# A change to a kernel

A Trainium2 kernel in raw Bass. Each change is traced through the code before it is run; then its result is given, and at the end why.

## The inputs

From the reference program:

~~~python
kernel_name = 'mk_metaformer_d4_conv_nchw256_r4_406051'
~~~

The reference program's inputs, by name, type and shape:

~~~text
x: float32 [8, 64, 16, 16]
L0_conv_Wq: float32 [64, 64]
L0_conv_bq: float32 [64]
L0_conv_Wk: float32 [64, 64]
L0_conv_bk: float32 [64]
L0_conv_Wv: float32 [128, 64]
L0_conv_bv: float32 [128]
L0_conv_Wf: float32 [64, 64]
L0_conv_bf: float32 [64]
L0_conv_bn_gamma: float32 [64]
L0_conv_bn_beta: float32 [64]
L0_conv_bn_mean: float32 [64]
L0_conv_bn_var: float32 [64]
L0_ffn_router_w: float32 [8, 64]
L0_ffn_w1: float32 [8, 64, 64]
L0_ffn_b1: float32 [8, 64]
L0_ffn_w2: float32 [8, 64, 64]
L0_ffn_b2: float32 [8, 64]
L1_conv_qkv_w: float32 [192, 64]
L1_conv_qkv_b: float32 [192]
L1_conv_fc_w: float32 [4, 4]
L1_conv_fc_b: float32 [4]
L1_conv_ln_g: float32 [16]
L1_conv_ln_b: float32 [16]
L1_conv_proj_w: float32 [64, 64]
L1_conv_proj_b: float32 [64]
L1_ffn_gate_w: float32 [64, 16]
L1_ffn_gate_b: float32 [16]
L1_ffn_w1: float32 [16, 64, 128]
L1_ffn_w2: float32 [16, 64, 128]
L1_ffn_w3: float32 [16, 128, 64]
L2_conv_phi_w: float32 [24, 256]
L2_conv_phi_b: float32 [24]
L2_conv_rms_w: float32 [256]
L2_conv_alpha_pre: float32 [1]
L2_conv_alpha_post: float32 [1]
L2_conv_alpha_res: float32 [1]
L2_conv_conv_w: float32 [64, 64, 3, 3]
L2_conv_conv_b: float32 [64]
L2_ffn_router_w: float32 [8, 64]
L2_ffn_w1: float32 [8, 64, 64]
L2_ffn_b1: float32 [8, 64]
L2_ffn_w2: float32 [8, 64, 64]
L2_ffn_b2: float32 [8, 64]
L3_conv_codebook: float32 [256, 64]
L3_ffn_gate_w: float32 [64, 8]
L3_ffn_gate_b: float32 [8]
L3_ffn_W1: float32 [8, 64, 128]
L3_ffn_b1: float32 [8, 128]
L3_ffn_W2: float32 [8, 128, 64]
L3_ffn_b2: float32 [8, 64]
~~~

## The kernel

This version passes the check below. Parts that the changes do not touch are left out, as marked.

~~~python
import concourse.bass as bass
from concourse import mybir
from contextlib import ExitStack
B, C, H, W = 8, 64, 16, 16
P = 128
NT = B * H * W // P
HALF = NT // 2
NPIX = H * W
DILS = (1, 2, 4, 8)
PADX = 8
CODES = 256
EPS_C, EPS_T = 1e-6, 1e-5
MOE = [dict(E=8, D2=64, act="gelu", skip=True, norm=True, swiglu=False),
       dict(E=16, D2=128, act="silu", skip=False, norm=True, swiglu=True),
       dict(E=8, D2=64, act="gelu", skip=True, norm=True, swiglu=False),
       dict(E=8, D2=128, act="gelu", skip=False, norm=False, swiglu=False)]
PACKS = {
    "c0": [("wqkv", P, 256), ("xT", P, NT * C), ("bqkv", P, 256), ("ident", P, P), ("headmask", P, 128),
           ("headmean", P, P), ("blockmask", P, 16)],
    "c1": [("xR", P, NT * C), ("wf", P, 64), ("bf", P, 64), ("bng", P, 64), ("bnb", P, 64),
           ("bnm", P, 64), ("bnv", P, 64)],
    "r": [("rw0", P, 8), ("rw1", P, 16), ("rw2", P, 8), ("rw3", P, 8), ("gb1", P, 16), ("gb3", P, 8),
# ... lines 23 to 33 left out
STAGED = ("m0", "m1", "m2", "m3")
WSCALE = 64.0
CSCALE = 16.0
SPLIT = [("c0", "wqkv"), ("r", "rw0"), ("m0", "w1_0"), ("m0", "w2_0"), ("l1", "qkvw"), ("r", "rw1"), ("m1", "w1_1"),
         ("m1", "wu_1"), ("m1", "w2_1"), ("l2", "convw"), ("r", "rw2"), ("m2", "w1_2"), ("m2", "w2_2"), ("l2", "cbT"),
         ("r", "rw3"), ("m3", "w1_3"), ("m3", "w2_3")]
HALF_PACK = [("identh", P, P), ("rowshift", P, 3 * P), ("sel0", 16, 4 * P), ("sel1", 32, 16 * P), ("sel3", 16, 8 * P)]
def pack_columns(spec):
    at, where = 0, {}
    for name, rows, cols in spec:
        where[name] = (at, rows, cols)
        at += cols
    return where, at
def metaformer(nc: bass.Bass, dram, codebook, out):
    fp32, fp16, i32, u32 = mybir.dt.float32, mybir.dt.float16, mybir.dt.int32, mybir.dt.uint32
    ALU = mybir.AluOpType
    ACT = mybir.ActivationFunctionType
    AX = mybir.AxisListType.X
    ctx = ExitStack()
    with ctx:
        def sb(name, shape, dt=fp32):
            return ctx.enter_context(nc.sbuf_tensor(name, shape, dt))
        def sem(name):
            return ctx.enter_context(nc.semaphore(name))
        packs, K = {}, {}
        kvx_mem = sb("kvx_mem", [P, 3 * (NT + 2 * PADX) * 2 * C])
# ... lines 60 to 73 left out
        WH, WL = {}, {}
# ... lines 75 to 78 left out
        res = sb("res", [P, NT, C])
        base = sb("base", [P, NT, C])
        xn = sb("xn", [P, NT, C])
        xt = sb("xt", [P, NT, 2, C], fp16)
        xs = sb("xs", [P, NT * P], fp16)
        bst = sb("bst", [P, NT, 6])
        mv = sb("mv", [P, NT, 2])
        veps = sb("veps", [P, 64])
        rstd = sb("rstd", [P, 64])
        seed = sb("seed", [P, 64], i32)
        qkv = kvx_mem[:, 0:NT * 256].rearrange("p (t c) -> p t c", c=256)
        big = sb("big", [P, 2 * 2304])
# ... lines 91 to 117 left out
        fq = qC[:, :, :].rearrange("p i (t c) -> p (i t) c", c=C)
        stack = kvx_mem[:, 0:3 * NT * P // 2].bitcast(fp16).rearrange("p (r x t) -> p r x t", r=3, t=P)
        probe = sb("probe", [1, 2])
        zrow = sb("zrow", [1, 512], fp16)
        xsum = sb("xsum", [P, 64])
        pooled = sb("pooled", [P, 64])
        pooledT = sb("pooledT", [64, P])
        phig = sb("phig", [64, 24, 4])
        phis = sb("phis", [64, 24])
        co = sb("co", [P, 24])
        hx = sb("hx", [P, 24])
        rs4 = sb("rs4", [P, 4])
        sc = sb("sc", [P, 8])
        cbs = sb("cbs", [P, 64])
        cc, cb2 = kvx_mem[:, 0:CODES], kvx_mem[:, CODES:2 * CODES]
        zc = kvx_mem[:, 512:1024].rearrange("p (a c) -> p a c", a=2)
        nd = kvx_mem[:, 1024:1536].rearrange("p (a c) -> p a c", a=2)
        mx8 = sb("mx8", [P, NT, 8])
        ix8 = sb("ix8", [P, NT, 8], u32)
        zz = sb("zz", [P, NT])
        zq = kvx_mem[:, 2048:2048 + NT * C].rearrange("p (t c) -> p t c", c=C)
        rl = sb("rl", [P, NT, 16])
        rp = sb("rp", [P, NT, 16])
        rk = sb("rk", [P, NT, 16])
        o1 = sb("o1", [P, NT, 16])
        o2 = sb("o2", [P, NT, 16])
        rm = [sb(f"rm{i}", [P, NT]) for i in range(6)]
        c2 = sb("c2", [P, NT, 32], fp16)
        cT = sb("cT", [32, NT * P], fp16)
        b2s = sb("b2s", [16, 2, 64], fp16)
        b2f = sb("b2f", [16, 64])
        DEPTH = 8
        HIGH_LAG, LOW_LAG, LAG = 2, 3, 5
# ... lines 151 to 155 left out
        u = big[:, 0:ring].rearrange("p (a c) -> p a c", a=DEPTH)
        bank = [ctx.enter_context(nc.psum_tensor(f"bank{i}", [P, 512], fp32)) for i in range(8)]
        loaded = {pk: sem("loaded_" + pk) for pk in packs}
        S = {n: sem(n) for n in (
            "vec_step src_ready high_ready low_ready halves_T chan_act chan_vec wsplit_high wsplit "
            "consts_set qkv_out qkv_in sq_ready qk_normed q_T q_chan kv_out kv_sq "
            "kvn_out heads_ready gate_out gmax_ready gexp_ready gated wf_in wf_out "
            "logits_out sub_ready exp_ready comb_ready comb_T comb_act comb_vec b2_ready "
            "h_out act_out branch_in cb_out weighted unit_high unit_low_vec unit_low_pool second_out acc_in "
            "kv1_out kv1_in shift_out shift_in att_sub att_exp stk_ready mix_set mix_out pb_out pbias_in "
            "cent_ready fsq_ready proj_out "
            "pads_set stack_T stack_act xsum_ready pool_out phis_ready poolT_in co_out cz_ready "
            "ce_ready conv_out cb_sq zz_ready zc_ready dot_out dot_in idx_ready gathered vqdone stored").split()}
        block = ctx.enter_context(nc.Block())
        chunks = 4
        SPL = ["ln0", "ln1", "ln2", "stk", "fln", "ln3", "ln4", "ln5", "ln6", "ln7"]
        TRN = [x for x in SPL if x != "ln4"]
        units = [m["E"] * m["D2"] // P for m in MOE]
        first_unit = [chunks * sum(units[:m]) for m in range(4)]
        def tiles(h, i, k):
            return slice(2 * i + h, 2 * (i + k) + h - 1, 2)
        def low_on_pool(m, k):
            return MOE[m]["swiglu"] or k % 2 == 1
        def lows(m, k, pool):
            before = sum(low_on_pool(a, b) == pool for a in range(m) for b in range(chunks * units[a]))
            return before + sum(low_on_pool(m, b) == pool for b in range(k + 1))
        AFTER_MOE = ("ln2", "ln4", "ln6")
        @block.sync
        def _(sp):
            for pk in ("c0", "r", "m1", "l2", "m3"):
                sp.dma_start(packs[pk], dram[pk]).then_inc(loaded[pk], 16)
            for c in range(chunks):
                sp.wait_ge(S["acc_in"], 3 * chunks + c + 1)
                t = slice(4 * c, 4 * c + 4)
                sp.dma_start(out[:, t, :], res[:, t, :]).then_inc(S["stored"], 16)
            sp.wait_ge(S["stored"], 16 * chunks)
        @block.gpsimd
        def _(pool):
            nc.gpsimd.memset(ones[:, :], 1.0).then_inc(S["consts_set"], 1)
            nc.gpsimd.memset(zrow[:, :], 0.0).then_inc(S["consts_set"], 1)
            nc.gpsimd.memset(probe[:, :], 0.0).then_inc(S["consts_set"], 1)
            for n, (pk, name) in enumerate(SPLIT):
                pool.wait_ge(loaded[pk], 16)
                nc.gpsimd.tensor_scalar(K[name], K[name], WSCALE, 1.0, ALU.mult, ALU.mult)\
                    .then_inc(S["wsplit_high"], 1)
                pool.wait_ge(S["wsplit_high"], 2 * n + 1)
                nc.gpsimd.tensor_copy(WH[name], K[name]).then_inc(S["wsplit_high"], 1)
                pool.wait_ge(S["wsplit_high"], 2 * n + 2)
                nc.gpsimd.tensor_tensor(WL[name], K[name], WH[name], ALU.subtract).then_inc(S["wsplit"], 1)
            def unit_lows(m):
                for k in range(chunks * units[m]):
                    if low_on_pool(m, k):
                        n = first_unit[m] + k
                        pool.wait_ge(S["unit_high"], n + 1)
                        nc.gpsimd.tensor_tensor(gl[:, n % DEPTH, :], gw[:, n % DEPTH, :], gh[:, n % DEPTH, :],
                                                ALU.subtract).then_inc(S["unit_low_pool"], 1)
            unit_lows(0)
            pool.wait_ge(S["second_out"], chunks * units[0])
            for x in (0, PADX + NT):
                nc.gpsimd.memset(kvx[:, :, x:x + PADX, :, :].rearrange("p r x a c -> p r (x a c)"), 0.0)\
                    .then_inc(S["pads_set"], 1)
            unit_lows(1)
            unit_lows(2)
            for x in range(NT):
                pool.wait_ge(S["idx_ready"], x + 1)
                nc.gpsimd.indirect_dma_start(
                    out=zq[:, x, :], out_offset=None, in_=codebook,
                    in_offset=bass.IndirectOffsetOnAxis(ap=ix8[:, x, 0:1], axis=0)).then_inc(S["gathered"], 16)
            unit_lows(3)
        @block.scalar
        def _(act):
            for pk in ("c1", "half", "m0", "l1", "m2"):
                act.dma_start(packs[pk], dram[pk]).then_inc(loaded[pk], 16)
            def high(name, c, src=xn):
                act.wait_ge(S["src_ready"], chunks * SPL.index(name) + c + 1)
                nc.scalar.activation(xt[:, 4 * c:4 * c + 4, 0, :], src[:, 4 * c:4 * c + 4, :], ACT.Copy)\
                    .then_inc(S["high_ready"], 1)
            def split(name):
                src = {"stk": stk, "fln": fx}.get(name, xn)
                for c in range(2 if name in AFTER_MOE else 0, chunks):
                    high(name, c, src)
                if name in TRN:
                    act.wait_ge(S["halves_T"], 2 * TRN.index(name) + 1)
                    nc.scalar.activation(xs[:, 0:1024], bank[6][:, :].bitcast(fp16), ACT.Copy)\
                        .then_inc(S["chan_act"], 1)
            def load_table(function):
                act.wait_ge(S["consts_set"], 3)
                nc.scalar.activation(probe[:, 1:2], probe[:, 0:1], function)
            def moe(m):
                cfg = MOE[m]
                E = cfg["E"]
                act.wait_ge(S["sub_ready"], m + 1)
                nc.scalar.activation(rp[:, :, 0:E], rl[:, :, 0:E], ACT.Exp).then_inc(S["exp_ready"], 1)
                load_table(ACT.Silu if cfg["swiglu"] else ACT.Gelu)
                act.wait_ge(S["comb_T"], 2 * m + 1)
                nc.scalar.activation(cT[0:2 * E, 0:1024], bank[4][0:2 * E, :].bitcast(fp16), ACT.Copy)\
                    .then_inc(S["comb_act"], 1)
                N = chunks * units[m]
                for k in range(N + LAG + 1):
                    n = first_unit[m] + k
                    if k == N + 3 and m < 3:
                        high(f"ln{2 * m + 2}", 0)
                        high(f"ln{2 * m + 2}", 1)
                    if k < N:
                        act.wait_ge(S["h_out"], n + 1)
                        if n >= DEPTH:
                            act.wait_ge(S["second_out"], n - DEPTH + 1)
                        if cfg["swiglu"]:
                            nc.scalar.activation(g[:, n % DEPTH, :], bank[k % 2][:, :], ACT.Silu, scale=1 / WSCALE)\
                                .then_inc(S["act_out"], 1)
                        else:
                            nc.scalar.activation(g[:, n % DEPTH, :], bank[k % 4][:, :], ACT.Gelu,
                                                 bias=K[f"b1_{m}"][:, k % units[m]:k % units[m] + 1],
                                                 scale=1 / WSCALE).then_inc(S["act_out"], 1)
                    if HIGH_LAG <= k < N + HIGH_LAG:
                        n -= HIGH_LAG
                        act.wait_ge(S["weighted"], n + 1)
                        nc.scalar.activation(gh[:, n % DEPTH, :], gw[:, n % DEPTH, :], ACT.Copy)\
                            .then_inc(S["unit_high"], 1)
            split("ln0")
            act.wait_ge(S["qkv_in"], 8)
            nc.scalar.activation(big[:, 0:2048].rearrange("p (t c) -> p t c", c=P), qkv[:, :, 0:P], ACT.Square)\
                .then_inc(S["sq_ready"], 1)
            for j in range(2):
                act.wait_ge(S["q_T"], j + 1)
                nc.scalar.activation(qC[:, 4 * j:4 * j + 4, :], bank[6 + j][:, :], ACT.Copy)\
                    .then_inc(S["q_chan"], 1)
            act.wait_ge(S["gmax_ready"], 1)
            for j in range(4):
                nc.scalar.activation(eg[:, j, :], bank[2 + j // 2][:, 256 * (j % 2):256 * (j % 2) + 256], ACT.Exp,
                                     bias=small[:, 4 + j:5 + j], scale=1.0 / 128,
                                     accum_out=small[:, 8 + j:9 + j]).then_inc(S["gexp_ready"], 1)
            split("ln1")
            act.wait_ge(loaded["r"], 16)
            act.wait_ge(S["wsplit"], len(SPLIT))
            moe(0)
            load_table(ACT.Exp)
            split("ln2")
            for n in range(8):
                i, r = n // 2, 2 * (n % 2)
                act.wait_ge(S["shift_out"], n + 1)
                for kv in range(2):
                    nc.scalar.activation(kvx[:, r, PADX:PADX + NT, kv, 16 * i:16 * i + 16],
                                         bank[n][:, :].rearrange("p (x a c) -> p x a c", a=2, c=16)[:, :, kv, :],
                                         ACT.Copy).then_inc(S["shift_in"], 1)
            act.wait_ge(S["att_sub"], 1)
            nc.scalar.activation(le[:, :, :, :, :], lg[:, :, :, :, :], ACT.Exp, scale=8 ** -0.5)\
                .then_inc(S["att_exp"], 1)
            split("stk")
            act.wait_ge(S["cent_ready"], 1)
            nc.scalar.activation(fq[:, :, :], fx[:, :, :], ACT.Square).then_inc(S["fsq_ready"], 1)
            split("fln")
            split("ln3")
# ... lines 309 to 311 left out
            for x in range(NT):
                if x == 8:
                    act.wait_ge(S["cz_ready"], 1)
                    nc.scalar.activation(hx[:, 8:24], co[:, 8:24], ACT.Exp).then_inc(S["ce_ready"], 1)
                    nc.scalar.activation(hx[:, 0:8], co[:, 0:8], ACT.Exp, scale=-1.0).then_inc(S["ce_ready"], 1)
                act.wait_ge(S["stack_T"], x + 1)
                nc.scalar.activation(stack[:, :, x, :], bank[2 + x % 4][:, 0:3 * P].rearrange("p (r t) -> p r t", r=3),
                                     ACT.Copy).then_inc(S["stack_act"], 1)
            split("ln5")
            moe(2)
            load_table(ACT.Exp)
            split("ln6")
            act.wait_ge(S["zz_ready"], 1)
            for x in range(NT):
                if x >= 2:
                    act.wait_ge(S["dot_in"], x - 1)
                nc.scalar.activation(zc[:, x % 2, :], cc, ACT.Identity, bias=zz[:, x:x + 1])\
                    .then_inc(S["zc_ready"], 1)
            split("ln7")
            moe(3)
        @block.vector
        def _(dve):
            V = nc.vector
            steps = [0]
            def seq(ins):
                steps[0] += 1
                ins.then_inc(S["vec_step"], 1)
                dve.wait_ge(S["vec_step"], steps[0])
            def bc(ap, n):
                return ap.unsqueeze(len(ap.shape)).broadcast_to(list(ap.shape) + [n])
            def row(ap, n):
                return ap.unsqueeze(1).broadcast_to([ap.shape[0], n] + list(ap.shape[1:]))
            def guess(dst, src, n):
                bits = seed[:, 0:n]
                seq(V.tensor_scalar(bits, src.bitcast(i32), 1, None, ALU.arith_shift_right))
                return V.tensor_scalar(dst.bitcast(i32), bits, -1.0, float(0x5F3759DF), ALU.mult, ALU.add)
            def rsqrt(dst, src, n):
                seq(guess(dst, src, n))
                bits = seed[:, 0:n]
                tmp = bits.bitcast(fp32)
                for _ in range(3):
                    seq(V.scalar_tensor_tensor(tmp, dst, -0.5, dst, ALU.mult, ALU.mult))
                    seq(V.tensor_tensor(tmp, tmp, src, ALU.mult))
                    seq(V.scalar_tensor_tensor(dst, tmp, 1.5, dst, ALU.add, ALU.mult))
            def low(name, c, src=xn):
                t = slice(4 * c, 4 * c + 4)
                dve.wait_ge(S["high_ready"], chunks * SPL.index(name) + c + 1)
                V.tensor_tensor(xt[:, t, 1, :], src[:, t, :], xt[:, t, 0, :], ALU.subtract)\
                    .then_inc(S["low_ready"], 1)
            def split(name):
                src = {"stk": stk, "fln": fx}.get(name, xn)
                for c in range(2 if name in AFTER_MOE else 0, chunks):
                    low(name, c, src)
                if name in TRN:
                    dve.wait_ge(S["halves_T"], 2 * TRN.index(name) + 2)
                    V.tensor_copy(xs[:, 1024:2048], bank[7][:, :].bitcast(fp16)).then_inc(S["chan_vec"], 1)
            def stats(src, x0, x1, eps):
                for x in range(x0, x1):
                    last = V.bn_stats(bst[:, x, :], src[:, x, :])
                seq(last)
                for x in range(x0, x1):
                    last = V.bn_aggr(mv[:, x, :], bst[:, x, :])
                seq(last)
                seq(V.tensor_scalar_add(veps[:, x0:x1], mv[:, x0:x1, 1], eps))
            def normed(src, x0, x1):
                seq(V.tensor_tensor(xn[:, x0:x1, :], src[:, x0:x1, :], bc(mv[:, x0:x1, 0], C), ALU.subtract))
                for x in range(x0, x1, 4):
                    V.tensor_tensor(xn[:, x:x + 4, :], xn[:, x:x + 4, :], bc(rstd[:, x:x + 4], C), ALU.mult)\
                        .then_inc(S["src_ready"], 1)
            def ln(s, src, eps):
                x0 = 8 if f"ln{s}" in AFTER_MOE else 0
                stats(src, x0, NT, eps)
                rsqrt(rstd[:, x0:NT], veps[:, x0:NT], NT - x0)
                normed(src, x0, NT)
                dve.wait_ge(S["src_ready"], chunks * SPL.index(f"ln{s}") + chunks)
                split(f"ln{s}")
            def routing(m):
                cfg = MOE[m]
                E = cfg["E"]
# ... lines 391 to 399 left out
                seq(V.tensor_reduce(mxl, L, AX, ALU.max))
                V.tensor_tensor(L, L, bc(mxl, E), ALU.subtract).then_inc(S["sub_ready"], 1)
                if cfg["skip"]:
                    V.tensor_tensor(base[:, :, :], res[:, :, :], xn[:, :, :], ALU.add)
# ... lines 404 to 427 left out
                seq(V.tensor_scalar_mul(hi, Pb, CSCALE))
                V.scalar_tensor_tensor(lo, Pb, CSCALE, hi, ALU.mult, ALU.subtract).then_inc(S["comb_ready"], 1)
                if f"b2_{m}" in K:
                    seq(V.tensor_scalar_mul(b2s[:, 0, :], K[f"b2_{m}"], WSCALE))
# ... lines 432 to 435 left out
            def moe(m):
                cfg = MOE[m]
                routing(m)
                U = units[m]
                N = chunks * U
                for k in range(N + LAG + 1):
                    n = first_unit[m] + k
                    if k < N:
                        dve.wait_ge(S["act_out"], n + 1)
                        src = g[:, n % DEPTH, :]
                        if cfg["swiglu"]:
                            V.tensor_tensor(u[:, n % DEPTH, :], src, bank[2 + k % 2][:, :], ALU.mult)\
                                .then_inc(S["branch_in"], 1)
                            dve.wait_ge(S["branch_in"], k + 1)
                            src = u[:, n % DEPTH, :]
                        dve.wait_ge(S["cb_out"], n + 1)
                        V.tensor_tensor(gw[:, n % DEPTH, :], src, bank[4 + k % 2][:, :], ALU.mult)\
                            .then_inc(S["weighted"], 1)
                    if LOW_LAG <= k < N + LOW_LAG and not low_on_pool(m, k - LOW_LAG):
                        n -= LOW_LAG
                        dve.wait_ge(S["unit_high"], n + 1)
                        V.tensor_tensor(gl[:, n % DEPTH, :], gw[:, n % DEPTH, :], gh[:, n % DEPTH, :],
                                        ALU.subtract).then_inc(S["unit_low_vec"], 1)
                    if k == N and m < 3:
                        rsqrt(rstd[:, 0:8], veps[:, 0:8], 8)
                        normed(res, 0, 8)
                    if k == N + LAG and m < 3:
                        low(f"ln{2 * m + 2}", 0)
                        low(f"ln{2 * m + 2}", 1)
                    if k == LAG + 2 * U + 1 and m < 3:
                        dve.wait_ge(S["acc_in"], m * chunks + 2)
                        stats(res, 0, 8, EPS_C)
                    if k > LAG and (k - LAG) % U == 0:
                        c = (k - LAG) // U - 1
                        dve.wait_ge(S["second_out"], first_unit[m] + U * (c + 1))
                        src = base if cfg["skip"] else res
                        t = slice(4 * c, 4 * c + 4)
                        acc = bank[6 + c % 2][:, 0:256].rearrange("p (t c) -> p t c", c=C)
                        V.scalar_tensor_tensor(res[:, t, :], acc, 1 / (WSCALE * CSCALE), src[:, t, :],
                                               ALU.mult, ALU.add).then_inc(S["acc_in"], 1)
                dve.wait_ge(S["acc_in"], (m + 1) * chunks)
# ... lines 477 to 579 left out
            seq(V.tensor_reduce(lm[:, :], lg3, AX, ALU.max))
            V.tensor_tensor(lg3, lg3, bc(lm[:, :], 9), ALU.subtract).then_inc(S["att_sub"], 1)
            dve.wait_ge(S["att_exp"], 1)
            seq(V.tensor_reduce(ls[:, :], le3, AX, ALU.add))
# ... lines 584 to 596 left out
            for c in range(chunks):
                q = slice(32 * c, 32 * c + 32)
                V.tensor_tensor(s3[:, q, :], s3[:, q, :], bc(ls[:, q], 8), ALU.mult).then_inc(S["src_ready"], 1)
            dve.wait_ge(S["src_ready"], chunks * SPL.index("stk") + chunks)
            split("stk")
            V.tensor_tensor(base[:, :, :], res[:, :, :], row(pbias[:, :], NT), ALU.add).then_inc(S["stk_ready"], 1)
            dve.wait_ge(S["mix_out"], 1)
            for h in range(2):
# ... lines 605 to 610 left out
            seq(V.tensor_scalar_mul(small[:, :], small[:, :], 1.0 / 16))
            V.tensor_tensor(f3, f3, bc(small[:, :], 16), ALU.subtract).then_inc(S["cent_ready"], 1)
            dve.wait_ge(S["fsq_ready"], 1)
            seq(V.tensor_reduce(veps[:, :], fq[:, :, :].rearrange("p x (t c) -> p (x t) c", c=16), AX, ALU.add))
            seq(V.tensor_scalar(veps[:, :], veps[:, :], 1.0 / 16, 1e-5, ALU.mult, ALU.add))
            rsqrt(rstd[:, :], veps[:, :], 64)
            for c in range(chunks):
                q = slice(16 * c, 16 * c + 16)
                V.tensor_tensor(f3[:, q, :], f3[:, q, :], bc(rstd[:, q], 16), ALU.mult).then_inc(S["src_ready"], 1)
            dve.wait_ge(S["src_ready"], chunks * SPL.index("fln") + chunks)
            split("fln")
            dve.wait_ge(S["proj_out"], 1)
# ... lines 623 to 629 left out
            ln(4, res, EPS_C)
            V.tensor_reduce(xsum[:, :], xn[:, :, :].rearrange("p x c -> p c x"), AX, ALU.add).then_inc(S["xsum_ready"], 1)
            dve.wait_ge(loaded["l2"], 16)
            seq(V.tensor_tensor(phig[:, :, :], K["phi"].rearrange("p (k n) -> p k n", n=4), row(K["rms"], 24), ALU.mult))
            V.tensor_reduce(phis[:, :], phig[:, :, :], AX, ALU.add).then_inc(S["phis_ready"], 1)
            dve.wait_ge(S["pool_out"], 1)
            V.tensor_scalar_mul(pooledT[:, :], bank[6][0:64, 0:P], 1.0 / NPIX).then_inc(S["poolT_in"], 1)
            seq(V.tensor_scalar_mul(pooled[:, :], bank[6][:, P:P + 64], 1.0 / NPIX))
            seq(V.tensor_tensor(cbs[:, :], pooled[:, :], pooled[:, :], ALU.mult))
            seq(V.tensor_reduce(sc[:, 0:1], cbs[:, :], AX, ALU.add))
            seq(V.tensor_scalar(sc[:, 0:1], sc[:, 0:1], 1.0 / 64, 1e-20, ALU.mult, ALU.add))
            rsqrt(sc[:, 1:2], sc[:, 0:1], 1)
            dve.wait_ge(S["co_out"], 1)
            seq(V.scalar_tensor_tensor(co[:, :], bank[7][:, 0:24], sc[:, 1:2], K["phib"], ALU.mult, ALU.add))
            V.tensor_tensor(co[:, :], co[:, :], K["alpha"], ALU.mult).then_inc(S["cz_ready"], 1)
            dve.wait_ge(S["ce_ready"], 2)
            seq(V.tensor_scalar_add(hx[:, 0:8], hx[:, 0:8], 1.0))
            seq(V.reciprocal(hx[:, 0:8], hx[:, 0:8]))
            V.tensor_reduce(sc[:, 2:4], hx[:, 0:8].rearrange("p (a n) -> p a n", n=4), AX, ALU.add)
            M = hx[:, 8:24].rearrange("p (a b) -> p a b", b=4)
            MT = hx[:, 8:24].rearrange("p (a b) -> p b a", b=4)
            for _ in range(20):
                for v in (M, MT):
                    seq(V.tensor_reduce(rs4[:, :], v, AX, ALU.add))
                    seq(V.reciprocal(rs4[:, :], rs4[:, :]))
# ... lines 655 to 659 left out
            seq(V.tensor_scalar_mul(cbs[:, :], K["convb"], sc[:, 3:4]))
            seq(V.scalar_tensor_tensor(base[:, :, :], xn[:, :, :], sc[:, 4:5], res[:, :, :], ALU.mult, ALU.add))
            seq(V.tensor_tensor(base[:, :, :], base[:, :, :], row(cbs[:, :], NT), ALU.add))
            for h in range(2):
                dve.wait_ge(S["conv_out"], h + 1)
                last = V.scalar_tensor_tensor(res[:, 8 * h:8 * h + 8, :],
                                              bank[h][:, :].rearrange("p (x c) -> p x c", c=C), sc[:, 5:6],
                                              base[:, 8 * h:8 * h + 8, :], ALU.mult, ALU.add)
            seq(last)
            ln(5, res, EPS_T)
            moe(2)
            ln(6, res, EPS_C)
            dve.wait_ge(S["wsplit"], len(SPLIT))
            V.tensor_tensor(cb2, K["cbT"], K["cbT"], ALU.mult).then_inc(S["cb_sq"], 1)
            seq(V.tensor_tensor(fq[:, :, :], xn[:, :, :], xn[:, :, :], ALU.mult))
            V.tensor_reduce(zz[:, :], fq[:, :, :], AX, ALU.add)
            dve.wait_ge(S["dot_out"], 1)
            V.tensor_scalar_mul(cc, bank[5][:, 0:CODES], WSCALE ** -2).then_inc(S["zz_ready"], 1)
            for x in range(NT):
                n, e = x // 2, x % 2
                if e == 0:
                    dve.wait_ge(S["dot_out"], n + 2)
                dve.wait_ge(S["zc_ready"], x + 1)
                V.scalar_tensor_tensor(nd[:, e, :], bank[n % 4][:, 256 * e:256 * e + 256], 2.0 / WSCALE,
                                       zc[:, e, :], ALU.mult, ALU.subtract).then_inc(S["dot_in"], 1)
                dve.wait_ge(S["dot_in"], x + 1)
                seq(V.max(mx8[:, x, :], nd[:, e, :]))
                V.max_index(ix8[:, x, :], mx8[:, x, :], nd[:, e, :]).then_inc(S["idx_ready"], 1)
            dve.wait_ge(S["gathered"], 16 * NT)
            seq(V.tensor_tensor(zq[:, :, :], zq[:, :, :], xn[:, :, :], ALU.subtract))
            seq(V.tensor_tensor(zq[:, :, :], zq[:, :, :], xn[:, :, :], ALU.add))
            seq(V.tensor_tensor(res[:, :, :], res[:, :, :], zq[:, :, :], ALU.add))
            dve.wait_ge(S["vec_step"], steps[0])
            ln(7, res, EPS_T)
            moe(3)
        @block.tensor
        def _(pe):
            T = nc.tensor
            ident = K["ident"]
            def transposed(name):
                for j in range(2):
                    if name in AFTER_MOE:
                        pe.wait_ge(S["acc_in"], chunks * AFTER_MOE.index(name) + 3 + j)
                    for x in range(8):
                        if x % 4 == 0:
                            pe.wait_ge(S["low_ready"], chunks * SPL.index(name) + 2 * j + x // 4 + 1)
                        mm = T.transpose(bank[6 + j][:, :].bitcast(fp16)[:, P * x:P * x + P],
                                         xt[:, 8 * j + x, :, :].rearrange("p a c -> p (a c)"), K["identh"])
                    mm.then_inc(S["halves_T"], 1)
            def chan_ready(name):
                pe.wait_ge(S["chan_act"], TRN.index(name) + 1)
                pe.wait_ge(S["chan_vec"], TRN.index(name) + 1)
            def project(dst, x, name):
                T.matmul(dst, xs[:, P * x:P * x + P], WH[name], start=True, stop=False)
                return T.matmul(dst, xs[:, P * x:P * x + P], WL[name], start=False, stop=True)
            def keep_warm(n):
                for _ in range(n):
                    T.matmul(bank[7][:, :], xs[:, 0:P], xs[:, 0:512], start=True, stop=True)
            def split_weights(name):
                pe.wait_ge(S["wsplit"], [b for _, b in SPLIT].index(name) + 1)
            def moe(m):
                cfg = MOE[m]
                E, U = cfg["E"], units[m]
                sel = K["sel1" if m == 1 else "sel3" if m == 3 else "sel0"]
                N = chunks * U
                n0 = first_unit[m]
                ahead = 0 if cfg["swiglu"] else 1
                def first(k):
# ... lines 728 to 735 left out
                    for name, dst in names:
                        T.matmul(dst[:, :], WH[name][:, P * un:P * un + P], x, start=True, stop=False)
                        mm = T.matmul(dst[:, :], WL[name][:, P * un:P * un + P], x, start=False, stop=True)
                    mm.then_inc(S["h_out"], 1)
                def spread(k):
                    n, c, un = n0 + k, k // U, k % U
                    if k >= 2:
                        pe.wait_ge(S["weighted"], n - 1)
                    T.matmul(bank[4 + k % 2][:, :], sel[:, P * un:P * un + P], cT[0:2 * E, 512 * c:512 * c + 512],
                             start=True, stop=True).then_inc(S["cb_out"], 1)
                def second(k):
                    n, c, un = n0 + k, k // U, k % U
                    out_bank = bank[6 + c % 2]
                    if un == 0:
                        if m * chunks + c >= 2:
                            pe.wait_ge(S["acc_in"], m * chunks + c - 1)
                        if not cfg["swiglu"]:
                            for t in range(4):
# ... lines 754 to 758 left out
                    for part, a in ((gh, 0), (gl, 1)):
# ... lines 760 to 762 left out
                        for t in range(4):
                            for b, w in ((0, WH), (1, WL)):
                                mm = T.matmul(out_bank[:, 64 * t:64 * t + 64],
# ... lines 766 to 768 left out
                                              stop=(un == U - 1 and a == 1), skip_group_check=True)
                    mm.then_inc(S["second_out"], 1)
                chan_ready(f"ln{2 * m + 1}")
                split_weights(f"w2_{m}")
                for x in range(NT):
                    mm = project(bank[5][:, E * x:E * x + E], x, f"rw{m}")
                mm.then_inc(S["logits_out"], 1)
                first(0)
                first(1)
                keep_warm(20)
                pe.wait_ge(S["comb_ready"], m + 1)
                for j in range(2):
                    for x in range(8):
                        mm = T.transpose(bank[4 + j][0:2 * E, :].bitcast(fp16)[:, P * x:P * x + P],
                                         c2[:, 8 * j + x, 0:2 * E], K["identh"])
                    mm.then_inc(S["comb_T"], 1)
                keep_warm(6)
                pe.wait_ge(S["comb_act"], m + 1)
# ... lines 787 to 800 left out
            for n in range(8):
                if n >= 4:
                    pe.wait_ge(S["qkv_in"], n - 3)
                for e in range(2):
                    mm = project(bank[n % 4][:, 256 * e:256 * e + 256], 2 * n + e, "wqkv")
                mm.then_inc(S["qkv_out"], 1)
            pe.wait_ge(S["qk_normed"], 1)
            for i in range(HALF):
                mm = T.transpose(bank[6 + i // 4][:, P * (i % 4):P * (i % 4) + P],
                                 q1[:, 2 * i:2 * i + 2, :], ident)
                if i % 4 == 3:
                    mm.then_inc(S["q_T"], 1)
            pe.wait_ge(S["qk_normed"], 2)
            for h in range(2):
                for j in range(4):
                    for e in range(2):
                        tt = 2 * (2 * j + e) + h
                        mm = T.matmul(bank[4][64 * h:64 * h + 64, P * j:P * j + P], qkv[:, tt, 64:128],
                                      qkv[:, tt, 128:256], start=(j == 0 and e == 0), stop=(j == 3 and e == 1),
                                      skip_group_check=True)
            mm.then_inc(S["kv_out"], 1)
            pe.wait_ge(S["kv_sq"], 1)
            T.matmul(bank[5][:, 0:64], K["headmean"], kvs[:, :], start=True, stop=True).then_inc(S["kvn_out"], 1)
            pe.wait_ge(S["heads_ready"], 1)
            pe.wait_ge(S["q_chan"], 2)
            for bd, b0 in ((bdg, 2), (bdc, 0)):
                for j in range(4):
                    mm = T.matmul(bank[b0 + j // 2][:, 256 * (j % 2):256 * (j % 2) + 256], bd[:, j, :, :].rearrange("p a c -> p (a c)"),
                                  qC[:, 2 * j:2 * j + 2, :], start=True, stop=True)
            mm.then_inc(S["gate_out"], 1)
            pe.wait_ge(S["gated"], 4)
            pe.wait_ge(S["wf_in"], 1)
            pe.wait_ge(S["consts_set"], 1)
            for h in range(2):
                q = slice(64 * h, 64 * h + 64)
                for j in range(2):
# ... lines 837 to 839 left out
                    for x in range(8):
                        mm = T.matmul(bank[2 * h + j][q, 64 * x:64 * x + 64],
                                      qkg[q, :, :].rearrange("p j (y x) -> p (j y) x", x=W)[:, :, 8 * j + x],
                                      wfs[q, :], start=False, stop=True, skip_group_check=True)
            mm.then_inc(S["wf_out"], 1)
            transposed("ln1")
            moe(0)
# ... lines 847 to 852 left out
            for n in range(8):
                if n >= 4:
                    pe.wait_ge(S["kv1_in"], n - 3)
                for e in range(2):
                    mm = project(bank[n % 4][:, 192 * e:192 * e + 192], 2 * n + e, "qkvw")
                mm.then_inc(S["kv1_out"], 1)
            pe.wait_ge(S["kv1_in"], 8)
            pe.wait_ge(S["pbias_in"], 1)
            for n in range(8):
                i = n // 2
                mm = T.matmul(bank[n][:, :], K["shift"][:, P * n:P * n + P],
                              kvx[:, 1, PADX:PADX + NT, :, 16 * i:16 * i + 16], start=True, stop=True)
                mm.then_inc(S["shift_out"], 1)
            for name, weight, done in (("stk", "mix", "mix_out"), ("fln", "projs", "proj_out")):
                transposed(name)
                chan_ready(name)
                for x in range(NT):
                    mm = project(bank[x // 8][:, 64 * (x % 8):64 * (x % 8) + 64], x, weight)
                mm.then_inc(S[done], 1)
            transposed("ln3")
            moe(1)
            pe.wait_ge(S["low_ready"], chunks * SPL.index("ln4") + chunks)
            for x in range(NT):
                if x >= 4:
                    pe.wait_ge(S["stack_act"], x - 3)
                T.matmul(bank[2 + x % 4][:, 0:3 * P], xt[:, x, :, :].rearrange("p a c -> p (a c)"), K["rowshift"],
                         start=True, stop=True).then_inc(S["stack_T"], 1)
                if x == 3:
                    pe.wait_ge(S["xsum_ready"], 1)
                    T.matmul(bank[6][0:64, 0:P], xsum[:, :], K["samebatch"], start=True, stop=True)
                    T.matmul(bank[6][:, P:P + 64], K["samebatch"], xsum[:, :], start=True, stop=True)\
                        .then_inc(S["pool_out"], 1)
                if x == 7:
                    pe.wait_ge(S["poolT_in"], 1)
                    pe.wait_ge(S["phis_ready"], 1)
                    T.matmul(bank[7][:, 0:24], pooledT[:, :], phis[:, :], start=True, stop=True)\
                        .then_inc(S["co_out"], 1)
            split_weights("convw")
            for h in range(2):
                T.matmul(bank[h][:, :], zrow[:, 0:P], zrow[:, :], start=True, stop=False, skip_group_check=True)
            for x in range(NT):
                pe.wait_ge(S["stack_act"], x + 1)
                for x0, x1 in ((max(x - 1, 0), min(x + 2, 8)), (max(x - 1, 8), min(x + 2, NT))):
                    if x0 >= x1:
                        continue
                    dst = bank[x0 // 8][:, 64 * (x0 % 8):64 * (x0 % 8) + 64 * (x1 - x0)]
                    for r in range(3):
                        for w in (WH, WL):
                            taps = w["convw"][:, 192 * r + 64 * (x0 - x + 1):192 * r + 64 * (x1 - x + 1)]
                            mm = T.matmul(dst, stack[:, r, x, :], taps, start=False, stop=(x == NT - 1),
                                          skip_group_check=True)
                if x in (8, NT - 1):
                    mm.then_inc(S["conv_out"], 1)
            transposed("ln5")
            moe(2)
            transposed("ln6")
            pe.wait_ge(S["cb_sq"], 1)
            T.matmul(bank[5][:, 0:CODES], K["halfones"], cb2, start=True, stop=True).then_inc(S["dot_out"], 1)
            chan_ready("ln6")
            split_weights("cbT")
            for n in range(8):
                if n >= 4:
                    pe.wait_ge(S["dot_in"], 2 * (n - 3))
                for e in range(2):
                    mm = project(bank[n % 4][:, 256 * e:256 * e + 256], 2 * n + e, "cbT")
                mm.then_inc(S["dot_out"], 1)
            transposed("ln7")
            moe(3)
def kernel(**inputs):
    import numpy as np
    import concourse.bacc as bacc
    from concourse.bass_utils import run_bass_kernel_spmd
    v = {k: np.asarray(a) for k, a in inputs.items()}
    two = lambda a: np.concatenate([a, a], axis=0)
    every = lambda a: np.broadcast_to(a, (P,) + a.shape)
    x = v["x"]
    parts = {"ident": np.eye(P, dtype=np.float32)}
# ... lines 930 to 964 left out
    parts["lng"] = np.tile(v["L1_conv_ln_g"], 8)[:, None]
    parts["lnb"] = np.broadcast_to(np.tile(v["L1_conv_ln_b"], 8)[:, None], (P, P))
# ... lines 967 to 981 left out
    for name, E, per, size in (("sel0", 8, 2, 1.0), ("sel1", 16, 1, 1 / WSCALE), ("sel3", 8, 1, 1.0)):
        expert = np.arange(E // per * P) // (P // per)
        parts[name] = (np.tile(np.arange(E), 2)[:, None] == expert[None, :]) * size
    def pack(spec, dtype):
        where, width = pack_columns(spec)
        a = np.zeros((P, width), dtype)
        for name, (at, rows, cols) in where.items():
            a[0:rows, at:at + cols] = parts[name].astype(dtype) if dtype != np.float32 else parts[name]
        return a
# ... lines 991 to 996 left out
    for name, a in arrays.items():
        dram[name[3:]] = nc.dram_tensor(name, a.shape, mybir.dt.from_np(a.dtype), kind="ExternalInput").ap()
    codebook = dram.pop("codebook")
    out = nc.dram_tensor("out_tokens", (P, NT, C), mybir.dt.float32, kind="ExternalOutput").ap()
# ... lines 1001 to 1005 left out
~~~

## The check

Each version is built for the chip and then run in the instruction-level simulator with its race detector on. The run must end, and the outputs must be finite and agree with the reference within bounds. A version can fail by a data race, a semaphore race, a deadlock, NaN or inf, wrong values, a read of memory that it has not written, or a refusal by the build. The simulator fills memory that was never written with NaN and refuses most reads of bytes that still belong to an earlier tile.

## Change 1, to the kernel above

~~~diff
--- before.py
+++ after.py
@@ -129,13 +129,14 @@
         rs4 = sb("rs4", [P, 4])
         sc = sb("sc", [P, 8])
         cbs = sb("cbs", [P, 64])
-        cc, cb2 = kvx_mem[:, 0:CODES], kvx_mem[:, CODES:2 * CODES]
-        zc = kvx_mem[:, 512:1024].rearrange("p (a c) -> p a c", a=2)
-        nd = kvx_mem[:, 1024:1536].rearrange("p (a c) -> p a c", a=2)
+        cb2 = big[:, 0:CODES]
+        code_norm = sb("code_norm", [1, 2, CODES], fp16)
+        minus = sb("minus", [1, P], fp16)
+        nd = kvx_mem[:, 0:NT * CODES].rearrange("p (a c) -> p a c", a=NT)
         mx8 = sb("mx8", [P, NT, 8])
         ix8 = sb("ix8", [P, NT, 8], u32)
         zz = sb("zz", [P, NT])
-        zq = kvx_mem[:, 2048:2048 + NT * C].rearrange("p (t c) -> p t c", c=C)
+        zq = kvx_mem[:, NT * CODES:NT * (CODES + C)].rearrange("p (t c) -> p t c", c=C)
         rl = sb("rl", [P, NT, 16])
         rp = sb("rp", [P, NT, 16])
         rk = sb("rk", [P, NT, 16])
@@ -165,7 +166,7 @@
             "kv1_out kv1_in shift_out shift_in att_sub att_exp stk_ready mix_set mix_out pb_out pbias_in "
             "cent_ready fsq_ready proj_out "
             "pads_set stack_T stack_act xsum_ready pool_out phis_ready poolT_in co_out cz_ready "
-            "ce_ready conv_out cb_sq zz_ready zc_ready dot_out dot_in idx_ready gathered vqdone stored").split()}
+            "ce_ready conv_out cb_sq norm_out norm_set zz_ready dot_out nd_ready max_ready idx_ready gathered0 gathered1 gathered2 gathered3 stored").split()}
         block = ctx.enter_context(nc.Block())
         chunks = 4
         SPL = ["ln0", "ln1", "ln2", "stk", "fln", "ln3", "ln4", "ln5", "ln6", "ln7"]
@@ -194,6 +195,7 @@
             nc.gpsimd.memset(ones[:, :], 1.0).then_inc(S["consts_set"], 1)
             nc.gpsimd.memset(zrow[:, :], 0.0).then_inc(S["consts_set"], 1)
             nc.gpsimd.memset(probe[:, :], 0.0).then_inc(S["consts_set"], 1)
+            nc.gpsimd.memset(minus[:, :], -WSCALE / 2).then_inc(S["consts_set"], 1)
             for n, (pk, name) in enumerate(SPLIT):
                 pool.wait_ge(loaded[pk], 16)
                 nc.gpsimd.tensor_scalar(K[name], K[name], WSCALE, 1.0, ALU.mult, ALU.mult)\
@@ -215,12 +217,14 @@
                 nc.gpsimd.memset(kvx[:, :, x:x + PADX, :, :].rearrange("p r x a c -> p r (x a c)"), 0.0)\
                     .then_inc(S["pads_set"], 1)
             unit_lows(1)
+            nc.gpsimd.tensor_tensor(cb2, K["cbT"], K["cbT"], ALU.mult).then_inc(S["cb_sq"], 1)
             unit_lows(2)
             for x in range(NT):
                 pool.wait_ge(S["idx_ready"], x + 1)
                 nc.gpsimd.indirect_dma_start(
                     out=zq[:, x, :], out_offset=None, in_=codebook,
-                    in_offset=bass.IndirectOffsetOnAxis(ap=ix8[:, x, 0:1], axis=0)).then_inc(S["gathered"], 16)
+                    in_offset=bass.IndirectOffsetOnAxis(ap=ix8[:, x, 0:1], axis=0))\
+                    .then_inc(S[f"gathered{x // 4}"], 16)
             unit_lows(3)
         @block.scalar
         def _(act):
@@ -323,10 +327,10 @@
             split("ln6")
             act.wait_ge(S["zz_ready"], 1)
             for x in range(NT):
-                if x >= 2:
-                    act.wait_ge(S["dot_in"], x - 1)
-                nc.scalar.activation(zc[:, x % 2, :], cc, ACT.Identity, bias=zz[:, x:x + 1])\
-                    .then_inc(S["zc_ready"], 1)
+                act.wait_ge(S["dot_out"], x // 2 + 1)
+                nc.scalar.activation(nd[:, x, :], bank[x // 2 % 4][:, 256 * (x % 2):256 * (x % 2) + 256],
+                                     ACT.Identity, scale=2.0 / WSCALE, bias=zz[:, x:x + 1])\
+                    .then_inc(S["nd_ready"], 1)
             split("ln7")
             moe(3)
         @block.vector
@@ -639,6 +643,10 @@
             seq(V.tensor_reduce(sc[:, 0:1], cbs[:, :], AX, ALU.add))
             seq(V.tensor_scalar(sc[:, 0:1], sc[:, 0:1], 1.0 / 64, 1e-20, ALU.mult, ALU.add))
             rsqrt(sc[:, 1:2], sc[:, 0:1], 1)
+            dve.wait_ge(S["norm_out"], 1)
+            seq(V.tensor_scalar_mul(code_norm[:, 0, :], bank[1][0:1, 0:CODES], WSCALE ** -2))
+            V.scalar_tensor_tensor(code_norm[:, 1, :], bank[1][0:1, 0:CODES], WSCALE ** -2, code_norm[:, 0, :],
+                                   ALU.mult, ALU.subtract).then_inc(S["norm_set"], 1)
             dve.wait_ge(S["co_out"], 1)
             seq(V.scalar_tensor_tensor(co[:, :], bank[7][:, 0:24], sc[:, 1:2], K["phib"], ALU.mult, ALU.add))
             V.tensor_tensor(co[:, :], co[:, :], K["alpha"], ALU.mult).then_inc(S["cz_ready"], 1)
@@ -669,28 +677,26 @@
             ln(5, res, EPS_T)
             moe(2)
             ln(6, res, EPS_C)
-            dve.wait_ge(S["wsplit"], len(SPLIT))
-            V.tensor_tensor(cb2, K["cbT"], K["cbT"], ALU.mult).then_inc(S["cb_sq"], 1)
-            seq(V.tensor_tensor(fq[:, :, :], xn[:, :, :], xn[:, :, :], ALU.mult))
-            V.tensor_reduce(zz[:, :], fq[:, :, :], AX, ALU.add)
-            dve.wait_ge(S["dot_out"], 1)
-            V.tensor_scalar_mul(cc, bank[5][:, 0:CODES], WSCALE ** -2).then_inc(S["zz_ready"], 1)
-            for x in range(NT):
-                n, e = x // 2, x % 2
-                if e == 0:
-                    dve.wait_ge(S["dot_out"], n + 2)
-                dve.wait_ge(S["zc_ready"], x + 1)
-                V.scalar_tensor_tensor(nd[:, e, :], bank[n % 4][:, 256 * e:256 * e + 256], 2.0 / WSCALE,
-                                       zc[:, e, :], ALU.mult, ALU.subtract).then_inc(S["dot_in"], 1)
-                dve.wait_ge(S["dot_in"], x + 1)
-                seq(V.max(mx8[:, x, :], nd[:, e, :]))
-                V.max_index(ix8[:, x, :], mx8[:, x, :], nd[:, e, :]).then_inc(S["idx_ready"], 1)
-            dve.wait_ge(S["gathered"], 16 * NT)
-            seq(V.tensor_tensor(zq[:, :, :], zq[:, :, :], xn[:, :, :], ALU.subtract))
-            seq(V.tensor_tensor(zq[:, :, :], zq[:, :, :], xn[:, :, :], ALU.add))
-            seq(V.tensor_tensor(res[:, :, :], res[:, :, :], zq[:, :, :], ALU.add))
-            dve.wait_ge(S["vec_step"], steps[0])
-            ln(7, res, EPS_T)
+            seq(V.scalar_tensor_tensor(fq[:, :, :], xn[:, :, :], -1.0, xn[:, :, :], ALU.mult, ALU.mult))
+            V.tensor_reduce(zz[:, :], fq[:, :, :], AX, ALU.add).then_inc(S["zz_ready"], 1)
+            for n in range(HALF):
+                for x in (2 * n, 2 * n + 1):
+                    dve.wait_ge(S["nd_ready"], x + 1)
+                    V.max(mx8[:, x, :], nd[:, x, :]).then_inc(S["max_ready"], 1)
+                for x in (2 * n, 2 * n + 1):
+                    dve.wait_ge(S["max_ready"], x + 1)
+                    V.max_index(ix8[:, x, :], mx8[:, x, :], nd[:, x, :]).then_inc(S["idx_ready"], 1)
+            for c in range(chunks):
+                t = slice(4 * c, 4 * c + 4)
+                dve.wait_ge(S[f"gathered{c}"], 16 * 4)
+                seq(V.tensor_tensor(zq[:, t, :], zq[:, t, :], xn[:, t, :], ALU.subtract))
+                seq(V.tensor_tensor(zq[:, t, :], zq[:, t, :], xn[:, t, :], ALU.add))
+                seq(V.tensor_tensor(res[:, t, :], res[:, t, :], zq[:, t, :], ALU.add))
+                stats(res, 4 * c, 4 * c + 4, EPS_T)
+            rsqrt(rstd[:, 0:NT], veps[:, 0:NT], NT)
+            normed(res, 0, NT)
+            dve.wait_ge(S["src_ready"], chunks * SPL.index("ln7") + chunks)
+            split("ln7")
             moe(3)
         @block.tensor
         def _(pe):
@@ -877,6 +883,10 @@
                     pe.wait_ge(S["stack_act"], x - 3)
                 T.matmul(bank[2 + x % 4][:, 0:3 * P], xt[:, x, :, :].rearrange("p a c -> p (a c)"), K["rowshift"],
                          start=True, stop=True).then_inc(S["stack_T"], 1)
+                if x == 1:
+                    pe.wait_ge(S["cb_sq"], 1)
+                    T.matmul(bank[1][0:1, 0:CODES], K["halfones"][:, 0:1], cb2, start=True, stop=True)\
+                        .then_inc(S["norm_out"], 1)
                 if x == 3:
                     pe.wait_ge(S["xsum_ready"], 1)
                     T.matmul(bank[6][0:64, 0:P], xsum[:, :], K["samebatch"], start=True, stop=True)
@@ -888,6 +898,7 @@
                     T.matmul(bank[7][:, 0:24], pooledT[:, :], phis[:, :], start=True, stop=True)\
                         .then_inc(S["co_out"], 1)
             split_weights("convw")
+            pe.wait_ge(S["norm_set"], 1)
             for h in range(2):
                 T.matmul(bank[h][:, :], zrow[:, 0:P], zrow[:, :], start=True, stop=False, skip_group_check=True)
             for x in range(NT):
@@ -906,15 +917,18 @@
             transposed("ln5")
             moe(2)
             transposed("ln6")
-            pe.wait_ge(S["cb_sq"], 1)
-            T.matmul(bank[5][:, 0:CODES], K["halfones"], cb2, start=True, stop=True).then_inc(S["dot_out"], 1)
             chan_ready("ln6")
             split_weights("cbT")
+            pe.wait_ge(S["consts_set"], 4)
             for n in range(8):
                 if n >= 4:
-                    pe.wait_ge(S["dot_in"], 2 * (n - 3))
-                for e in range(2):
-                    mm = project(bank[n % 4][:, 256 * e:256 * e + 256], 2 * n + e, "cbT")
+                    pe.wait_ge(S["nd_ready"], 2 * (n - 3))
+                for x in (2 * n, 2 * n + 1):
+                    dst = bank[n % 4][:, 256 * (x % 2):256 * (x % 2) + 256]
+                    for a in range(2):
+                        T.matmul(dst, minus[:, :], code_norm[:, a, :], start=(a == 0), stop=False)
+                    for w in (WH, WL):
+                        mm = T.matmul(dst, xs[:, P * x:P * x + P], w["cbT"], start=False, stop=(w is WL))
                 mm.then_inc(S["dot_out"], 1)
             transposed("ln7")
             moe(3)
~~~

### Trace

1. Hunks in order.
 - Buffers: `cc` and `zc` go. `cb2` moves to `big[:, 0:256]`. New `code_norm` is [1,2,256] fp16 and `minus` is [1,128] fp16. `nd` grows to `kvx_mem[:, 0:4096]`, and `zq` moves to columns 4096 to 5120.
 - Semaphores: `zc_ready`, `dot_in`, `gathered`, `vqdone` go; `norm_out`, `norm_set`, `nd_ready`, `max_ready`, `gathered0..3` come.
 - Pool: memset of `minus`, product `cb2` after `unit_lows(1)`, gathers increment one semaphore per four tiles.
 - Scalar: evacuates banks 0-3 into `nd`.
 - Vector: builds `code_norm` after the pooled rsqrt; new search loop; ln7 statistics per chunk.
 - Tensor: norm matmul into `bank[1][0:1, 0:256]` at x == 1, wait on `norm_set`, two K=1 matmuls before each codebook projection.

2. Is `cb2` in `big` written while `u = big[:, 0:ring]` is in use? Only the swiglu layer, m=1, writes `u`. `low_on_pool(1, k)` is always true, so `unit_lows(1)` ends with a wait for `unit_high` of the layer's last unit. Scalar reaches that increment after `act.wait_ge(S["weighted"], n + 1)`, and `weighted` is set by the multiply that reads `u`. The last reader is therefore done. Layers 2 and 3 take `src = g`, so `u` is not rewritten. Other views of `big` in the omitted declarations are unseen; the printed uses (the square in attention) come far earlier.

3. Who made `K["cbT"]`? Pool waited `loaded["l2"]`, scaled it by 64 and waited `wsplit_high` at 2n+1 before its copy. The square is a later Pool instruction, so even core skew, against which the Trainium skill's GPSIMD page warns, does not bite. Operands are SBUF only, legal for Pool.

4. Norm matmul: `K["halfones"][:, 0:1]` [128,1] and `cb2` [128,256] give [1,256] in bank 1. PE waits `cb_sq`. Bank 1 was last read by Scalar's Silu in moe(1), which precedes the final `unit_high` and thus `cb_sq`. The stack loop uses banks 2-5, the pooling banks 6 and 7. Vector reads after `norm_out`. The conv zeroing of banks 0 and 1 comes after `pe.wait_ge(S["norm_set"], 1)`. No collision on bank 1.

5. Does that wait form a cycle? PE at x == 1 needs Pool, which needs only moe(1). PE passes x == 3 (`pool_out`) and x == 4 (needs `stack_act` 1). Vector meets `pool_out`, sets `poolT_in`, then needs `norm_out`, already issued at x == 1, then `co_out` at x == 7. Scalar at x == 8 needs `cz_ready`, after `co_out`. PE at x == 12 needs `stack_act` 9, after `cz_ready`; `co_out` was issued at x == 7. No cycle.

6. `code_norm`: the first half is written under `seq`, so it has landed before the second op reads it; the second increments `norm_set`. Each has one PSUM input and an fp16 SBUF output, legal. PE waited `norm_set` before conv, hence before the projections. `minus` is covered by `pe.wait_ge(S["consts_set"], 4)`. The table loads wait for 3 of now 4 increments, all issued in a row by Pool; the fourth comes after the three awaited ones, so 3 still means ones, zrow and probe under in-order increments.

7. Arithmetic. `bank[1]` holds 4096·|c|², and `WSCALE ** -2` makes |c|². The high and low halves hold it to about 22 bits, or to fp16's subnormal step when small. Times -32 plus 64·z·c; scaled by 2/64 this is 2z·c - |c|². The bias is `zz`, now the sum of -x², so `nd` = -(distance), the sign of the old `2·dot - zc`. Rounding order differs from the old form by about one fp32 ulp of |z|²; only near ties could choose another code. That stays a small possibility.

8. Accumulation flags. For each x: `start` on a == 0, then three with `start=False`, `stop` on WL. The second x's `start` clears bits over the whole bank (the Trainium skill's PSUM page), but the first x's group of four is already complete, and data are not cleared. The K=1 and K=128 matmuls both start at row 0.

9. Bank reuse. n=0 to 3 fill banks 0-3; earlier readers from moe(2) are Scalar's Gelu, ahead of `chan_act` for ln6. n=4 waits `nd_ready` 2, both halves of bank 0; n=7 waits 8, both of bank 3. Scalar at x=0 waits `dot_out` 1, x=8 waits 5, x=15 waits 8. The old extra `dot_out` from the norm matmul is gone and the counts lost their +1 accordingly. moe(3) writes banks 0 and on only after Vector consumed every `nd`.

10. Does `nd` hit live bytes? `stack` is columns 0-3072; its PE reads precede the codebook matmuls on the same in-order queue, so `dot_out` closes it. The wait on `second_out` before the pad memsets hints that the unit rings also lie in `kvx_mem`; their layout is omitted. Under any such layout moe(2)'s readers are finished: PE's last `second` consumed both halves before the projections, Scalar's, Vector's and Pool's ring reads precede them. In moe(3), Scalar's first `g` write needs `h_out`, which follows `chan_ready("ln7")`, after every `max_index` and `zq` read. That holds whatever the overlap.

11. Search loop: x=0,1 wait `nd_ready` 1, 2, then `max_index` waits `max_ready` 1, 2; x=14,15 wait 15, 16. One engine alone increments `max_ready`, in order. `zz_ready` sits on the reduce itself, and `fq` was waited by `seq`.

12. Gathers: tile x increments `gathered{x // 4}`; four DMAs of 16 make 64, and `16 * 4` needs all of them. The Trainium skill's DMA page warns that partial counts prove nothing; 64 is the full sum, so each chunk's bytes have landed. The index read by the DMA follows `idx_ready` x+1. Bounds: 5120 of 12288 columns.

13. Could the last chunks be normalised too early? Each chunk's `res` add is under `seq`, then `stats` on its four tiles; `rsqrt` and `normed` follow all four chunks. `normed` overwrites `xn` after the last `zq` add. ln6's high and low reads of `xn` finished in `split`. `src_ready` gains exactly four, making 40 for index 9.

14. Removed waits: `wsplit` on Vector guarded the square of cbT, now on Pool. `vec_step` at the end repeated what `seq` had done. New space is 1280 bytes per partition and four semaphores; the total cannot be formed.

15. Weighing: no fault found. The riskiest access is `cb2` in `big`, closed by `pool.wait_ge(S["unit_high"], n + 1)` on moe(1)'s last unit. Next come near-tie code choices and the omitted ring layout. Forecast: the version should pass.

Verdict before the run: it passes the check (chance of passing: 83 in 100).

### Result

The version passed the check.

## Why change 1 passed

A near version failed with a data race:

~~~text
PsumBankConflict: PSUM bank conflict (core 0): DVE READ(bank7) and the earlier PE WRITE(bank7) both use PSUM bank 7, partitions 0-31, and nothing orders them: the earlier instruction is PE instruction #2142 and engine DVE is only synchronized with PE instructions through #2137.
Prior Instruction I-6217 :  PE Matmult wait:S[phis_ready]>=1 out=[dt.float32@bank7_set:[[512, 128], [1, 24]]] in=[dt.float32@phis_set:[[24, 64], [1, 24]], dt.float32@pooledT_set:[[128, 64], [1, 128]]] start_tensor_calc=True stop_tensor_calc=True tile_size=(64, 128) tile_position=(0, 0)  update:S[co_out]++1
[cut]
~~~

From that version to this one:

~~~diff
--- before.py
+++ after.py
@@ -645,6 +645,6 @@
             rsqrt(sc[:, 1:2], sc[:, 0:1], 1)
             dve.wait_ge(S["norm_out"], 1)
-            seq(V.tensor_scalar_mul(code_norm[:, 0, :], bank[7][0:1, 256:512], WSCALE ** -2))
-            V.scalar_tensor_tensor(code_norm[:, 1, :], bank[7][0:1, 256:512], WSCALE ** -2, code_norm[:, 0, :],
+            seq(V.tensor_scalar_mul(code_norm[:, 0, :], bank[1][0:1, 0:CODES], WSCALE ** -2))
+            V.scalar_tensor_tensor(code_norm[:, 1, :], bank[1][0:1, 0:CODES], WSCALE ** -2, code_norm[:, 0, :],
                                    ALU.mult, ALU.subtract).then_inc(S["norm_set"], 1)
             dve.wait_ge(S["co_out"], 1)
@@ -886,5 +886,5 @@
                 if x == 1:
                     pe.wait_ge(S["cb_sq"], 1)
-                    T.matmul(bank[7][0:1, 256:512], K["halfones"][:, 0:1], cb2, start=True, stop=True)\
+                    T.matmul(bank[1][0:1, 0:CODES], K["halfones"][:, 0:1], cb2, start=True, stop=True)\
                         .then_inc(S["norm_out"], 1)
                 if x == 3:
@@ -899,5 +899,5 @@
                         .then_inc(S["co_out"], 1)
             split_weights("convw")
-            pe.wait_ge(S["poolT_in"], 1)
+            pe.wait_ge(S["norm_set"], 1)
             for h in range(2):
                 T.matmul(bank[h][:, :], zrow[:, 0:P], zrow[:, :], start=True, stop=False, skip_group_check=True)
@@ -920,5 +920,4 @@
             chan_ready("ln6")
             split_weights("cbT")
-            pe.wait_ge(S["norm_set"], 1)
             pe.wait_ge(S["consts_set"], 4)
             for n in range(8):
~~~

The likeliest place to break is the PSUM bank that holds the code norms. Tensor issues the norm matmul at x == 1 and runs on, while Vector reads the result much later, after the pooled `rsqrt`.

The near version put the norms in `bank[7][0:1, 256:512]`. At x == 7 Tensor writes `bank[7][:, 0:24]`, waiting only for `poolT_in` and `phis_ready`, both issued before Vector's norm reads. The message names exactly this: the matmul with `update:S[co_out]++1`, PE #2142, against a DVE read of bank 7 synchronized only through #2137. #2137 is likely the `pool_out` matmul, four stack matmuls earlier. Disjoint columns do not help: the Trainium skill's PSUM page keeps engines apart by bank and quadrant.

Here the norms sit in bank 1. The stack loop writes banks 2 to 5 and pooling banks 6 and 7, so Tensor's next write to bank 1 is the conv zeroing, behind `pe.wait_ge(S["norm_set"], 1)`. That increment sits on Vector's second read, and the first read was waited by `seq`. In the near version this place held a wait on `poolT_in`, which covers neither read. The earlier side closes too: `cb_sq` follows the last Silu read of bank 1.

On a chip. No chip run of this version is shown, and a pass in the simulator leaves that open.

The trace in hindsight. The forecast was right. Step 4 decided it: it set the conv zeroing behind `norm_set` and kept the other matmuls off bank 1. Step 5 then showed that the new wait closes no cycle.

Recounted: 12288 columns, 5120 used, 1280 bytes, four net semaphores, 64 per gather chunk and 40 for `src_ready` all hold. Step 7 took the contents of `halfones` for granted; they are in a left-out line. Steps 2 and 10 lean on unseen layouts. The pass settles, for the inputs tested, the near-tie doubt and the ring overlap. Step 15 ranked `cb2` as the riskiest access, while the near run points to the norm's bank.

To carry over. When a matmul result is parked in a PSUM bank and read late by another engine, list every later write by Tensor that touches that bank and quadrant, whatever its columns, and check that each is ordered against every read, as here by a wait for an increment on the last read.
